# A change to a kernel

A Trainium2 kernel in Tile for eight cores. Each change is traced through the code before it is run; then its result is given, and at the end why.

## The inputs

From the reference program:

~~~python
kernel_name = 'mk_seq_postln_d1_jaxref_r8_254fb9'
_drawn_inputs = setup_float32
def setup_float32(seed: int=0):
    np.random.seed(seed)
    _w = jnp.asarray
    def _L0_attn_setup():
        import jax, jax.numpy as jnp
        import numpy as np
        NUM_HEADS = 16
        HIDDEN = 128
        HEAD = HIDDEN // NUM_HEADS
        key = jax.random.key(0)
        k1, k2 = jax.random.split(key)
        embeddings = jax.random.normal(k1, (4, 256, HIDDEN), dtype=jnp.float32)
        w_qkv = jax.random.normal(k2, (HIDDEN, 3 * HIDDEN), dtype=jnp.float32) * (1.0 / np.sqrt(HIDDEN))
        return {'embeddings': embeddings, 'w_qkv': w_qkv}
    _L0_attn_in = _L0_attn_setup()
    def _L0_ffn_setup():
        import jax, jax.numpy as jnp
        import numpy as np
        B, S, D = (2, 64, 128)
        E, K, I = (16, 8, 128)
        I_SH = 128
        ROUTE_SCALE = 2.826
        key = jax.random.key(0)
        ks = jax.random.split(key, 8)
        s = 0.02
        return {'x': jax.random.normal(ks[0], (B, S, D), dtype=jnp.float32), 'gate_w': jax.random.normal(ks[1], (E, D), dtype=jnp.float32) * s, 'expert_bias': jnp.zeros((E,), dtype=jnp.float32), 'w_gate': jax.random.normal(ks[2], (E, I, D), dtype=jnp.float32) * s, 'w_up': jax.random.normal(ks[3], (E, I, D), dtype=jnp.float32) * s, 'w_down': jax.random.normal(ks[4], (E, D, I), dtype=jnp.float32) * s, 'shared_gate_w': jax.random.normal(ks[5], (I_SH, D), dtype=jnp.float32) * s, 'shared_up_w': jax.random.normal(ks[6], (I_SH, D), dtype=jnp.float32) * s, 'shared_down_w': jax.random.normal(ks[7], (D, I_SH), dtype=jnp.float32) * s}
    _L0_ffn_in = _L0_ffn_setup()
    _d = {'L0_attn_embeddings': _L0_attn_in['embeddings'], 'L0_attn_w_qkv': _L0_attn_in['w_qkv'], 'L0_ffn_gate_w': _L0_ffn_in['gate_w'], 'L0_ffn_expert_bias': _L0_ffn_in['expert_bias'], 'L0_ffn_w_gate': _L0_ffn_in['w_gate'], 'L0_ffn_w_up': _L0_ffn_in['w_up'], 'L0_ffn_w_down': _L0_ffn_in['w_down'], 'L0_ffn_shared_gate_w': _L0_ffn_in['shared_gate_w'], 'L0_ffn_shared_up_w': _L0_ffn_in['shared_up_w'], 'L0_ffn_shared_down_w': _L0_ffn_in['shared_down_w']}
    _x0 = _d['L0_attn_embeddings']
    _d['L0_attn_embeddings'] = jax.random.normal(jax.random.fold_in(jax.random.key(0), 1), (8, 512, 128), dtype=_x0.dtype)
    del _x0
    return _d
def setup_float32(seed=0):
    import zlib
    import numpy as np
    out = dict(_drawn_inputs(seed))
    spreads = {'L0_ffn_expert_bias': (0.0, 0.8)}
    factors = {'L0_ffn_gate_w': 8.0,
     'L0_ffn_w_gate': 8.0,
     'L0_ffn_w_up': 8.0,
     'L0_ffn_w_down': 8.0,
     'L0_ffn_shared_gate_w': 8.0,
     'L0_ffn_shared_up_w': 8.0,
     'L0_ffn_shared_down_w': 8.0}
    for name, (base, spread) in spreads.items():
        noise = np.random.default_rng([zlib.crc32(name.encode()), seed]).standard_normal(out[name].shape)
        drawn = base * np.exp(spread * noise) if base else spread * noise
        out[name] = jnp.asarray(drawn.astype(out[name].dtype))
    for name, factor in factors.items():
        out[name] = (out[name] * factor).astype(out[name].dtype)
    return out
def setup_inputs():
    return {k: jnp.asarray(v).astype(jnp.bfloat16) for k, v in setup_float32(0).items()}
~~~

## The kernel

This version passes the check below.

~~~python
import numpy as np
import concourse.bass as bass
import concourse.tile as tile
from concourse import mybir
BF = mybir.dt.bfloat16
F32 = mybir.dt.float32
ALU = mybir.AluOpType
ACTF = mybir.ActivationFunctionType
ENG = mybir.EngineType
D = 128
NB = 4
H = 16
HD = 8
E = 16
NT = 32
SCALE = 1.0 / float(np.sqrt(128.0))
ROUTE_SCALE = 2.826
EPS = 1e-5
def input_shard_spec():
    return {"L0_attn_embeddings": (("core_a", "core_b", "hbm"), None, None)}
def kernel(tc, ins, outs):
    nc = tc.nc
    x_in = ins["L0_attn_embeddings"]
    out = outs[0]
    with (
        tc.sbuf_pool(name="const", bufs=1) as cp,
        tc.sbuf_pool(name="work", bufs=2) as wp,
        tc.sbuf_pool(name="pexp", bufs=4) as pp,
        tc.psum_pool(name="psS", bufs=2) as psS,
        tc.psum_pool(name="psC", bufs=2) as psC,
        tc.psum_pool(name="psM", bufs=2) as psM,
        tc.tile_pool(name="dram", bufs=1, space=bass.MemoryType.DRAM) as dp,
        tc.manual_schedule(),
    ):
        x_tok = cp.tile([128, NB, D], BF, name="x_tok")
        nc.sync.dma_start(out=x_tok[:], in_=x_in[0, :, :].rearrange("(p b) d -> p b d", b=NB))
        wqkv = cp.tile([128, 3 * D], BF, name="wqkv")
        nc.scalar.dma_start(out=wqkv[:], in_=ins["L0_attn_w_qkv"][:, :])
        nc.scalar.preload_act_table_set("exp_and_others")
        mask_np = np.zeros((128, H), np.float32)
        for p in range(128):
            mask_np[p, p // HD] = 1.0
        mask_t = nc.inline_tensor(mask_np, name="hmask")
        mask = cp.tile([128, H], F32, name="mask")
        nc.sync.dma_start(out=mask[:], in_=mask_t[:, :])
        wT = {nm: cp.tile([128, E + 1, 128], BF, name="wT" + nm) for nm in "ugd"}
        for nm, key, skey in (
            ("u", "L0_ffn_w_up", "L0_ffn_shared_up_w"),
            ("g", "L0_ffn_w_gate", "L0_ffn_shared_gate_w"),
            ("d", "L0_ffn_w_down", "L0_ffn_shared_down_w"),
        ):
            nc.sync.dma_start_transpose(out=wT[nm][:, 0:E, :].rearrange("p e i -> p (e i)"), in_=ins[key][:, :, :].rearrange("e i d -> (e i) d"))
            nc.sync.dma_start_transpose(out=wT[nm][:, E, :], in_=ins[skey][:, :])
        gw = cp.tile([16, D], BF, name="gw")
        nc.sync.dma_start(out=gw[:], in_=ins["L0_ffn_gate_w"][:, :])
        ebias16 = cp.tile([128, E], BF, name="ebias16")
        nc.sync.dma_start(out=ebias16[:], in_=ins["L0_ffn_expert_bias"][:].partition_broadcast(128))
        zt = cp.tile([128, 512], BF, name="zt")
        nc.vector.memset(zt[:], 0.0)
        idf = cp.tile([128, 128], F32, name="idf")
        idb = cp.tile([128, 128], BF, name="idb")
        mhalf = cp.tile([128, 1], F32, name="mhalf")
        nc.gpsimd.memset(idf[:], 1.0)
        nc.gpsimd.affine_select(
            out=idf[:], in_=idf[:], pattern=[[-1, 128]], compare_op=ALU.is_equal,
            fill=0.0, base=0, channel_multiplier=1,
        )
        nc.vector.tensor_copy(out=idb[:], in_=idf[:])
        nc.vector.memset(mhalf[:], -0.5)
        vaug = cp.tile([128, NB, H, HD + 1], BF, name="vaug")
        nc.vector.memset(vaug[:], 1.0)
        warm = psC.tile([128, 512], F32, tag="c", name="warm")
        for i in range(5):
            nc.tensor.matmul(warm[:], lhsT=zt[:, 0:128], rhs=zt[:], start=True, stop=True)
        xt_ps = psM.tile([128, 512], BF, tag="m", name="xt_ps")
        for b in range(NB):
            nc.tensor.transpose(xt_ps[:, b * 128:(b + 1) * 128], x_tok[:, b, :], idb[:])
        xT = cp.tile([128, 512], BF, name="xT")
        nc.vector.tensor_copy(out=xT[:], in_=xt_ps[:])
        q_ps = psM.tile([128, 512], F32, tag="m", name="q_ps")
        nc.tensor.matmul(q_ps[:, 0:128], lhsT=wqkv[:, 0:D], rhs=xT[:, 0:128], start=True, stop=True)
        k_ps = psC.tile([128, 512], F32, tag="c", name="k_ps")
        nc.tensor.matmul(k_ps[:], lhsT=wqkv[:, D:2 * D], rhs=xT[:], start=True, stop=True)
        q2_ps = psS.tile([128, 512], F32, tag="S", name="q2_ps")
        nc.tensor.matmul(q2_ps[:, 128:512], lhsT=wqkv[:, 0:D], rhs=xT[:, 128:512], start=True, stop=True)
        v_ps = psM.tile([128, NB, D], F32, tag="m", name="v_ps")
        for b in range(NB):
            nc.tensor.matmul(v_ps[:, b, :], lhsT=xT[:, b * 128:(b + 1) * 128], rhs=wqkv[:, 2 * D:3 * D], start=True, stop=True)
        kT = cp.tile([128, 512], BF, name="kT")
        qT = cp.tile([128, 512], BF, name="qT")
        kTm = [cp.tile([128, 512], BF, name=f"kTm{h}") for h in range(H)]
        nc.vector.tensor_copy(out=qT[:, 0:128], in_=q_ps[:, 0:128])
        nc.vector.tensor_scalar_mul(kTm[0][:], k_ps[:], mask[:, 0:1])
        nc.scalar.activation(kTm[1][:], k_ps[:], ACTF.Copy, scale=mask[:, 1:2])
        nc.scalar.activation(kT[:], k_ps[:], ACTF.Copy)
        POOLH = (7, 9, 11, 12, 13, 14, 15)
        def kmask(h):
            eng = nc.gpsimd if h in POOLH else nc.vector
            eng.tensor_scalar(kTm[h][:], kT[:], mask[:, h:h + 1], None, ALU.mult)
        for h in range(2, H):
            if h not in (8, 10):
                kmask(h)
        gwT = cp.tile([128, 16], F32, name="gwT")
        ebias = cp.tile([128, E], F32, name="ebias")
        x1 = [cp.tile([128, D], F32, name=f"x1_{b}") for b in range(NB)]
        x1T = [cp.tile([128, 128], BF, name=f"x1T{b}") for b in range(NB)]
        uc = [cp.tile([128, E + 1, 128], BF, name=f"uc{b}") for b in range(NB)]
        us = {b: cp.tile([128, E, 128], BF, name=f"us{b}") for b in (1, 2)}
        cb = [cp.tile([128, E, 128], BF, name=f"cb{b}") for b in range(NB)]
        SENDS = ((0, 1), (2,), (3,))
        mine = [cp.tile([128, len(g) * D], BF, name=f"mine{k}") for k, g in enumerate(SENDS)]
        every = [cp.tile([128, 8, len(g) * D], BF, name=f"every{k}") for k, g in enumerate(SENDS)]
        cdram = dp.tile([NB, E, 128], BF, name="cdram")
        wt_cur = {}
        def wt_tr(nm, e0, n, first, last, base, tot):
            if first:
                wt_cur["ps"] = psM.tile([128, tot, 128], BF, tag="m", name="wt_ps")
            ps = wt_cur["ps"]
            for i in range(n):
                nc.tensor.transpose(ps[:, e0 - base + i, :], raw[nm][:, e0 + i, :], idb[:])
            if last:
                nc.vector.tensor_copy(out=wT[nm][:, base:base + tot, :], in_=ps[:])
        S_tiles, P_tiles, ctxs = {}, {}, {}
        def emit_S(n):
            b, t = divmod(n, 8)
            S = psS.tile([128, 2, NB, 128], F32, tag="S", name="S")
            S_tiles[n] = S
            for ii in range(2):
                for kb in range(NB):
                    nc.tensor.matmul(
                        S[:, ii, kb, :], lhsT=kTm[2 * t + ii][:, kb * 128:(kb + 1) * 128],
                        rhs=qT[:, b * 128:(b + 1) * 128], start=True, stop=True,
                    )
        def emit_exp(n):
            P = pp.tile([128, 2, NB, 128], BF, tag="P", name="P")
            P_tiles[n] = P
            nc.scalar.activation(P[:], S_tiles[n][:], ACTF.Exp, scale=SCALE)
        def emit_ctx(n):
            b, t = divmod(n, 8)
            if t == 0:
                ctxs[b] = psC.tile([128, H, HD + 1], F32, tag="c", name="ctx")
            P = P_tiles.pop(n)
            for ii in range(2):
                for kb in range(NB):
                    nc.tensor.matmul(
                        ctxs[b][:, 2 * t + ii, :], lhsT=P[:, ii, kb, :], rhs=vaug[:, kb, 2 * t + ii, :],
                        start=(t == 0 and ii == 0 and kb == 0),
                        stop=(t == 7 and ii == 1 and kb == NB - 1),
                        skip_group_check=True,
                    )
        st_ = {}
        def rstd_of(mv):
            ve = wp.tile([128, 1], F32, tag="ve", name="ve")
            nc.gpsimd.tensor_scalar(ve[:], mv[:, 1:2], EPS, None, ALU.add)
            r = wp.tile([128, 1], F32, tag="r", name="rstd")
            nc.gpsimd.tensor_tensor(r[:], ve[:], mhalf[:], ALU.pow)
            return r
        def ln1_a(b):
            ctx = ctxs[b]
            rec = wp.tile([128, H], F32, tag="rec", name="rec")
            nc.vector.reciprocal(rec[:], ctx[:, :, HD])
            at = wp.tile([128, H, HD], F32, tag="at", name="at")
            nc.vector.tensor_tensor(at[:], ctx[:, :, 0:HD], rec[:].unsqueeze(2).broadcast_to([128, H, HD]), ALU.mult)
            y = wp.tile([128, D], F32, tag="y", name="y")
            nc.vector.tensor_tensor(y[:], at[:].rearrange("p h d -> p (h d)"), x_tok[:, b, :], ALU.add)
            st = wp.tile([128, 6], F32, tag="st", name="st")
            nc.vector.bn_stats(st[:], y[:])
            mv = wp.tile([128, 2], F32, tag="mv", name="mv")
            nc.vector.bn_aggr(mv[:], st[:])
            r = rstd_of(mv)
            st_[b] = dict(y=y, mv=mv, r=r)
        def ln1_b(b):
            s = st_[b]
            eng = nc.vector if b == 3 else nc.gpsimd
            eng.tensor_scalar(x1[b][:], s["y"][:], s["mv"][:, 0:1], s["r"][:], ALU.subtract, ALU.mult)
        def ln1_c(b):
            xp = psM.tile([128, 128], F32, tag="m", name="xp")
            nc.tensor.transpose(xp[:], x1[b][:], idf[:])
            x1Tf = wp.tile([128, 128], F32, tag="x1Tf", name="x1Tf")
            nc.vector.tensor_copy(out=x1Tf[:], in_=xp[:])
            if b == 3:
                nc.vector.tensor_copy(out=x1T[b][:], in_=xp[:])
            else:
                nc.gpsimd.tensor_copy(out=x1T[b][:], in_=x1Tf[:])
            st_[b]["x1Tf"] = x1Tf
        def gate_a(b):
            gp = psM.tile([128, E], F32, tag="m", name="gp")
            nc.tensor.matmul(gp[:], lhsT=st_[b]["x1Tf"][:], rhs=gwT[:], start=True, stop=True)
            st_[b]["gp"] = gp
        def gate_b(b, silu):
            gp = st_[b]["gp"]
            s = wp.tile([128, E], F32, tag="s", name="s")
            ex = wp.tile([128, E], F32, tag="ex", name="ex")
            e1 = wp.tile([128, E], F32, tag="e1", name="e1")
            if not silu:
                nc.scalar.activation(ex[:], gp[:], ACTF.Exp, scale=-1.0)
                nc.vector.tensor_scalar_add(e1[:], ex[:], 1.0)
                nc.vector.reciprocal(s[:], e1[:])
            else:
                nc.vector.tensor_scalar_add(e1[:], gp[:], 1e-12)
                nc.scalar.activation(ex[:], e1[:], ACTF.Silu)
                rg = wp.tile([128, E], F32, tag="rg", name="rg")
                nc.vector.reciprocal(rg[:], e1[:])
                nc.vector.tensor_tensor(s[:], ex[:], rg[:], ALU.mult)
            sel = wp.tile([128, E], F32, tag="sel", name="sel")
            nc.vector.tensor_tensor(sel[:], s[:], ebias[:], ALU.add)
            m8 = wp.tile([128, 8], F32, tag="m8", name="m8")
            nc.vector.max(m8[:], sel[:])
            rep = wp.tile([128, E], F32, tag="rep", name="rep")
            nc.vector.match_replace(rep[:], m8[:], sel[:], -3.0e38)
            w = wp.tile([128, E], F32, tag="w", name="w")
            sw = wp.tile([128, 1], F32, tag="sw", name="sw")
            nc.vector.scalar_tensor_tensor(w[:], rep[:], -2.9e38, s[:], ALU.is_lt, ALU.mult, accum_out=sw[:])
            rs = wp.tile([128, 1], F32, tag="rs", name="rs")
            nc.vector.reciprocal(rs[:], sw[:])
            c = wp.tile([128, E], BF, tag="c", name="c")
            nc.vector.tensor_scalar(c[:], w[:], rs[:], ROUTE_SCALE, ALU.mult, ALU.mult)
            st_[b]["c"] = c
        def gate_c(b):
            ct = psM.tile([16, 128], BF, tag="m", name="ct")
            nc.tensor.transpose(ct[:], st_[b]["c"][:], idb[:])
            cT = wp.tile([16, 128], BF, tag="cT", name="cT")
            nc.vector.tensor_copy(out=cT[:], in_=ct[:])
            nc.sync.dma_start(out=cdram[b, :, :], in_=cT[:])
            nc.sync.dma_start(
                out=cb[b][:], in_=cdram[b, :, :].rearrange("e t -> (e t)").partition_broadcast(128)
            )
        def up_mm(b, e0):
            n = 4 if e0 < E else 1
            ps = psM.tile([128, n, 128], F32, tag="m", name="u_ps")
            for i in range(n):
                nc.tensor.matmul(ps[:, i, :], lhsT=wT["u"][:, e0 + i, :], rhs=x1T[b][:], start=True, stop=True)
            return ps
        def up(b, e0):
            ps = up_mm(b, e0)
            if e0 == E:
                nc.vector.tensor_copy(out=uc[b][:, E:E + 1, :], in_=ps[:])
            elif b in us:
                nc.vector.tensor_copy(out=us[b][:, e0:e0 + 4, :], in_=ps[:])
            else:
                nc.vector.tensor_tensor(uc[b][:, e0:e0 + 4, :], ps[:], cb[b][:, e0:e0 + 4, :], ALU.mult)
        def ucmul(b, e0, n, eng):
            eng.tensor_tensor(uc[b][:, e0:e0 + n, :], us[b][:, e0:e0 + n, :], cb[b][:, e0:e0 + n, :], ALU.mult)
        def gwt():
            gw_ps = psM.tile([128, 16], BF, tag="m", name="gw_ps")
            nc.tensor.transpose(gw_ps[:], gw[:], idb[0:16, 0:16])
            nc.vector.tensor_copy(out=gwT[:], in_=gw_ps[:])
            nc.vector.tensor_copy(out=ebias[:], in_=ebias16[:])
        fill = {n: [] for n in range(NT + 1)}
        fill[0].append(lambda: (kmask(8), nc.vector.tensor_copy(out=qT[:, 128:512], in_=q2_ps[:, 128:512])))
        fill[1].append(lambda: kmask(10))
        fill[8].insert(0, gwt)
        def at_step(n, f):
            fill[min(n, NT)].append(f)
        for b in range(3):
            n0 = 8 * (b + 1)
            at_step(n0, lambda b=b: (ln1_a(b), ln1_b(b)))
            at_step(n0 + 3, lambda b=b: ln1_c(b))
            at_step(n0 + 4, lambda b=b: gate_a(b))
            at_step(n0 + 5, lambda b=b: gate_b(b, False))
            if b < 2:
                at_step(n0 + 8, lambda b=b: gate_c(b))
        for k, e0 in enumerate((0, 4, 8, 12, 16)):
            at_step((20, 21, 22, 23, 24)[k], lambda e0=e0: up(1, e0))
            at_step((25, 26, 27, 28, 29)[k], lambda e0=e0: up(0, e0))
        at_step(30, lambda: up(2, 0))
        at_step(31, lambda: (up(2, 4), ucmul(1, 0, 4, nc.gpsimd), ucmul(1, 4, 4, nc.gpsimd)))
        FF = []
        for b in range(NB):
            FF += [(b, 0, 8), (b, 8, 8), (b, 16, 1)]
        g_t, sg_t, h_t, y_t = {}, {}, {}, {}
        def emit_g(m):
            b, e0, n = FF[m]
            if n == 8:
                g = psS.tile([128, n, 128], F32, tag="S", name="g")
            else:
                g = psM.tile([128, n, 128], F32, tag="m", name="g1")
            for i in range(n):
                nc.tensor.matmul(g[:, i, :], lhsT=wT["g"][:, e0 + i, :], rhs=x1T[b][:], start=True, stop=True)
            g_t[m] = g
        def emit_silu(m):
            b, e0, n = FF[m]
            sg = wp.tile([128, n, 128], BF, tag=f"sg{n}", name="sg", bufs=3)
            nc.scalar.activation(sg[:], g_t[m][:], ACTF.Silu)
            sg_t[m] = sg
        def emit_h(m):
            b, e0, n = FF[m]
            h = wp.tile([128, n, 128], BF, tag=f"h{n}", name="h")
            nc.vector.tensor_tensor(h[:], sg_t[m][:], uc[b][:, e0:e0 + n, :], ALU.mult)
            h_t[m] = h
        def emit_d(m):
            b, e0, n = FF[m]
            if e0 == 0:
                y_t[b] = psC.tile([128, D], F32, tag="c", name="yp")
            for i in range(n):
                e = e0 + i
                nc.tensor.matmul(y_t[b][:], lhsT=h_t[m][:, i, :], rhs=wT["d"][:, e, :], start=(e == 0), stop=False)
            if n == 1:
                nc.tensor.matmul(y_t[b][:], lhsT=idf[:], rhs=x1[b][:], start=False, stop=True)
        def ln2(b):
            z = y_t[b]
            st = wp.tile([128, 6], F32, tag="st", name="st2")
            nc.vector.bn_stats(st[:], z[:])
            mv = wp.tile([128, 2], F32, tag="mv", name="mv2")
            nc.vector.bn_aggr(mv[:], st[:])
            st_[b] = dict(mv=mv, r=rstd_of(mv))
        def ln2_b(b):
            mv, r = st_[b]["mv"], st_[b]["r"]
            k = [i for i, g in enumerate(SENDS) if b in g][0]
            j = SENDS[k].index(b)
            nc.vector.tensor_scalar(mine[k][:, j * D:(j + 1) * D], y_t[b][:], mv[:, 0:1], r[:], ALU.subtract, ALU.mult)
        cb3 = {}
        def gate_c3():
            pass
        def h3(e0):
            m = 9 if e0 < 8 else 10
            ps = up_mm(3, e0)
            o = e0 % 8
            hp = wp.tile([128, 4, 128], BF, tag="hp", name="hp")
            nc.vector.tensor_tensor(hp[:], sg_t[m][:, o:o + 4, :], ps[:], ALU.mult)
            cbp = psM.tile([128, 4, 128], BF, tag="m", name="cbp")
            for i in range(4):
                c = st_[3]["c"]
                nc.tensor.transpose(cbp[:, i, :], c[:, e0 + i:e0 + i + 1].broadcast_to([128, 128]), idb[:])
            if o == 0:
                h_t[m] = wp.tile([128, 8, 128], BF, tag="h8", name="h")
            nc.vector.tensor_tensor(h_t[m][:, o:o + 4, :], hp[:], cbp[:], ALU.mult)
            if e0 == 0:
                y_t[3] = psC.tile([128, D], F32, tag="c", name="yp")
            for i in range(4):
                e = e0 + i
                nc.tensor.matmul(y_t[3][:], lhsT=h_t[m][:, o + i, :], rhs=wT["d"][:, e, :], start=(e == 0), stop=False)
        emit_S(0)
        for n in range(NT):
            emit_exp(n)
            if n == 0:
                nc.vector.tensor_copy(
                    out=vaug[:, :, :, 0:HD], in_=v_ps[:].rearrange("p b (h d) -> p b h d", h=H)
                )
            if n + 1 < NT:
                emit_S(n + 1)
            else:
                emit_g(0)
            if n >= 1:
                emit_ctx(n - 1)
            for f in fill[n]:
                f()
        emit_ctx(NT - 1)
        ln1_a(3)
        emit_silu(0)
        emit_g(1)
        up(2, 8)
        up(2, 12)
        ln1_b(3)
        ln1_c(3)
        gate_c(2)
        emit_silu(1)
        emit_g(2)
        gate_a(3)
        emit_silu(2)
        emit_h(0)
        gate_b(3, True)
        emit_d(0)
        emit_g(3)
        emit_g(4)
        emit_silu(3)
        up(2, 16)
        ucmul(1, 8, 4, nc.gpsimd)
        ucmul(1, 12, 4, nc.gpsimd)
        gate_c3()
        emit_h(1)
        emit_d(1)
        emit_silu(4)
        emit_h(2)
        emit_g(5)
        emit_d(2)
        emit_silu(5)
        emit_h(3)
        emit_g(6)
        emit_d(3)
        ln2(0)
        emit_silu(6)
        emit_h(4)
        emit_g(7)
        emit_d(4)
        emit_h(5)
        emit_d(5)
        ln2_b(0)
        emit_silu(7)
        emit_g(8)
        emit_silu(8)
        emit_g(9)
        emit_silu(9)
        ln2(1)
        ucmul(2, 0, 8, nc.vector)
        emit_h(6)
        emit_d(6)
        ln2_b(1)
        ucmul(2, 8, 8, nc.vector)
        emit_h(7)
        emit_d(7)
        emit_g(10)
        emit_silu(10)
        emit_h(8)
        emit_d(8)
        up(3, 16)
        emit_g(11)
        emit_silu(11)
        h3(0)
        h3(4)
        ln2(2)
        h3(8)
        h3(12)
        ln2_b(2)
        emit_h(11)
        emit_d(11)
        ln2(3)
        ln2_b(3)
        with tc.collective(replica_groups=[list(range(8))], shared_outs=[e[:] for e in every], sems=3) as cc:
            for k, g in enumerate(SENDS):
                recv = cc.sems[k]
                inc = cc.remote_dma_broadcast_einops(every[k][:], mine[k][:], remote_sem=recv, repeat="R p f -> S p R f")
                cc.wait_inc(recv, inc, acquire=[every[k][:]])
        ov = out.rearrange("r (p b) d -> p r b d", b=NB)
        for k, g in enumerate(SENDS):
            for half in range(2):
                eng = nc.sync if half == 0 else nc.scalar
                rs = slice(4 * half, 4 * half + 4)
                eng.dma_start(
                    out=ov[:, rs, g[0]:g[0] + len(g), :],
                    in_=every[k][:, rs, :].rearrange("p r (b d) -> p r b d", d=D),
                )
~~~

## The check

Each version is built for the chip and then run in the instruction-level simulator with its race detector on. The run must end, and the outputs must be finite and agree with the reference within bounds. A version can fail by a data race, a semaphore race, a deadlock, NaN or inf, wrong values, a read of memory that it has not written, or a refusal by the build. The simulator fills memory that was never written with NaN and refuses most reads of bytes that still belong to an earlier tile. Tile gives a tile its slot at its first write; tiles of one tag take their slots in the order in which the code first writes them, while other ready work may be reordered; a deadlock over slots is found when the kernel is built.

## Change 1, to the kernel above

~~~diff
--- before.py
+++ after.py
@@ -6,7 +6,6 @@
 F32 = mybir.dt.float32
 ALU = mybir.AluOpType
 ACTF = mybir.ActivationFunctionType
-ENG = mybir.EngineType
 D = 128
 NB = 4
 H = 16
@@ -16,6 +15,7 @@
 SCALE = 1.0 / float(np.sqrt(128.0))
 ROUTE_SCALE = 2.826
 EPS = 1e-5
+SENDS = ((0, 1), (2,), (3,))
 def input_shard_spec():
     return {"L0_attn_embeddings": (("core_a", "core_b", "hbm"), None, None)}
 def kernel(tc, ins, outs):
@@ -32,30 +32,36 @@
         tc.tile_pool(name="dram", bufs=1, space=bass.MemoryType.DRAM) as dp,
         tc.manual_schedule(),
     ):
-        x_tok = cp.tile([128, NB, D], BF, name="x_tok")
-        nc.sync.dma_start(out=x_tok[:], in_=x_in[0, :, :].rearrange("(p b) d -> p b d", b=NB))
+        xT = cp.tile([128, 512], BF, name="xT")
+        nc.sync.dma_start_transpose(out=xT[:], in_=x_in[0, :, :])
         wqkv = cp.tile([128, 3 * D], BF, name="wqkv")
         nc.scalar.dma_start(out=wqkv[:], in_=ins["L0_attn_w_qkv"][:, :])
-        nc.scalar.preload_act_table_set("exp_and_others")
         mask_np = np.zeros((128, H), np.float32)
         for p in range(128):
             mask_np[p, p // HD] = 1.0
         mask_t = nc.inline_tensor(mask_np, name="hmask")
         mask = cp.tile([128, H], F32, name="mask")
-        nc.sync.dma_start(out=mask[:], in_=mask_t[:, :])
+        nc.scalar.dma_start(out=mask[:], in_=mask_t[:, :])
+        nc.scalar.preload_act_table_set("exp_and_others")
+        x_tok = cp.tile([128, NB, D], BF, name="x_tok")
+        gw = cp.tile([16, D], BF, name="gw")
+        ebias16 = cp.tile([128, E], BF, name="ebias16")
         wT = {nm: cp.tile([128, E + 1, 128], BF, name="wT" + nm) for nm in "ugd"}
         for nm, key, skey in (
             ("u", "L0_ffn_w_up", "L0_ffn_shared_up_w"),
             ("g", "L0_ffn_w_gate", "L0_ffn_shared_gate_w"),
             ("d", "L0_ffn_w_down", "L0_ffn_shared_down_w"),
         ):
-            nc.sync.dma_start_transpose(out=wT[nm][:, 0:E, :].rearrange("p e i -> p (e i)"), in_=ins[key][:, :, :].rearrange("e i d -> (e i) d"))
+            nc.sync.dma_start_transpose(
+                out=wT[nm][:, 0:E, :].rearrange("p e i -> p (e i)"),
+                in_=ins[key][:, :, :].rearrange("e i d -> (e i) d"),
+            )
             nc.sync.dma_start_transpose(out=wT[nm][:, E, :], in_=ins[skey][:, :])
-        gw = cp.tile([16, D], BF, name="gw")
-        nc.sync.dma_start(out=gw[:], in_=ins["L0_ffn_gate_w"][:, :])
-        ebias16 = cp.tile([128, E], BF, name="ebias16")
-        nc.sync.dma_start(out=ebias16[:], in_=ins["L0_ffn_expert_bias"][:].partition_broadcast(128))
-        zt = cp.tile([128, 512], BF, name="zt")
+            if nm == "u":
+                nc.sync.dma_start(out=x_tok[:], in_=x_in[0, :, :].rearrange("(b p) d -> p b d", p=128))
+                nc.sync.dma_start(out=gw[:], in_=ins["L0_ffn_gate_w"][:, :])
+                nc.sync.dma_start(out=ebias16[:], in_=ins["L0_ffn_expert_bias"][:].partition_broadcast(128))
+        zt = cp.tile([128, 128], BF, name="zt")
         nc.vector.memset(zt[:], 0.0)
         idf = cp.tile([128, 128], F32, name="idf")
         idb = cp.tile([128, 128], BF, name="idb")
@@ -69,19 +75,16 @@
         nc.vector.memset(mhalf[:], -0.5)
         vaug = cp.tile([128, NB, H, HD + 1], BF, name="vaug")
         nc.vector.memset(vaug[:], 1.0)
-        warm = psC.tile([128, 512], F32, tag="c", name="warm")
-        for i in range(5):
-            nc.tensor.matmul(warm[:], lhsT=zt[:, 0:128], rhs=zt[:], start=True, stop=True)
-        xt_ps = psM.tile([128, 512], BF, tag="m", name="xt_ps")
-        for b in range(NB):
-            nc.tensor.transpose(xt_ps[:, b * 128:(b + 1) * 128], x_tok[:, b, :], idb[:])
-        xT = cp.tile([128, 512], BF, name="xT")
-        nc.vector.tensor_copy(out=xT[:], in_=xt_ps[:])
-        q_ps = psM.tile([128, 512], F32, tag="m", name="q_ps")
+        warm = psM.tile([128, 128], F32, tag="m", name="warm")
+        def warmup(n):
+            for i in range(n):
+                nc.tensor.matmul(warm[:], lhsT=zt[:], rhs=zt[:], start=True, stop=True)
+        warmup(20)
+        q_ps = psC.tile([128, 512], F32, tag="c", name="q_ps")
         nc.tensor.matmul(q_ps[:, 0:128], lhsT=wqkv[:, 0:D], rhs=xT[:, 0:128], start=True, stop=True)
-        k_ps = psC.tile([128, 512], F32, tag="c", name="k_ps")
+        k_ps = psS.tile([128, 512], F32, tag="S", name="k_ps")
         nc.tensor.matmul(k_ps[:], lhsT=wqkv[:, D:2 * D], rhs=xT[:], start=True, stop=True)
-        q2_ps = psS.tile([128, 512], F32, tag="S", name="q2_ps")
+        q2_ps = psC.tile([128, 512], F32, tag="c", name="q2_ps")
         nc.tensor.matmul(q2_ps[:, 128:512], lhsT=wqkv[:, 0:D], rhs=xT[:, 128:512], start=True, stop=True)
         v_ps = psM.tile([128, NB, D], F32, tag="m", name="v_ps")
         for b in range(NB):
@@ -93,35 +96,21 @@
         nc.vector.tensor_scalar_mul(kTm[0][:], k_ps[:], mask[:, 0:1])
         nc.scalar.activation(kTm[1][:], k_ps[:], ACTF.Copy, scale=mask[:, 1:2])
         nc.scalar.activation(kT[:], k_ps[:], ACTF.Copy)
-        POOLH = (7, 9, 11, 12, 13, 14, 15)
         def kmask(h):
-            eng = nc.gpsimd if h in POOLH else nc.vector
+            eng = nc.gpsimd if h >= 13 else nc.vector
             eng.tensor_scalar(kTm[h][:], kT[:], mask[:, h:h + 1], None, ALU.mult)
-        for h in range(2, H):
-            if h not in (8, 10):
-                kmask(h)
         gwT = cp.tile([128, 16], F32, name="gwT")
         ebias = cp.tile([128, E], F32, name="ebias")
         x1 = [cp.tile([128, D], F32, name=f"x1_{b}") for b in range(NB)]
-        x1T = [cp.tile([128, 128], BF, name=f"x1T{b}") for b in range(NB)]
-        uc = [cp.tile([128, E + 1, 128], BF, name=f"uc{b}") for b in range(NB)]
+        x1T = cp.tile([128, 512], BF, name="x1T")
+        uc = [cp.tile([128, E, 128], BF, name=f"uc{b}") for b in range(3)]
         us = {b: cp.tile([128, E, 128], BF, name=f"us{b}") for b in (1, 2)}
-        cb = [cp.tile([128, E, 128], BF, name=f"cb{b}") for b in range(NB)]
-        SENDS = ((0, 1), (2,), (3,))
+        cb = [cp.tile([128, E, 128], BF, name=f"cb{b}") for b in range(2)]
         mine = [cp.tile([128, len(g) * D], BF, name=f"mine{k}") for k, g in enumerate(SENDS)]
         every = [cp.tile([128, 8, len(g) * D], BF, name=f"every{k}") for k, g in enumerate(SENDS)]
-        cdram = dp.tile([NB, E, 128], BF, name="cdram")
-        wt_cur = {}
-        def wt_tr(nm, e0, n, first, last, base, tot):
-            if first:
-                wt_cur["ps"] = psM.tile([128, tot, 128], BF, tag="m", name="wt_ps")
-            ps = wt_cur["ps"]
-            for i in range(n):
-                nc.tensor.transpose(ps[:, e0 - base + i, :], raw[nm][:, e0 + i, :], idb[:])
-            if last:
-                nc.vector.tensor_copy(out=wT[nm][:, base:base + tot, :], in_=ps[:])
+        cdram = dp.tile([2, E, 128], BF, name="cdram")
         S_tiles, P_tiles, ctxs = {}, {}, {}
-        def emit_S(n):
+        def emit_S(n, gap=0):
             b, t = divmod(n, 8)
             S = psS.tile([128, 2, NB, 128], F32, tag="S", name="S")
             S_tiles[n] = S
@@ -131,6 +120,8 @@
                         S[:, ii, kb, :], lhsT=kTm[2 * t + ii][:, kb * 128:(kb + 1) * 128],
                         rhs=qT[:, b * 128:(b + 1) * 128], start=True, stop=True,
                     )
+                if ii == 0:
+                    warmup(gap)
         def emit_exp(n):
             P = pp.tile([128, 2, NB, 128], BF, tag="P", name="P")
             P_tiles[n] = P
@@ -171,17 +162,13 @@
             st_[b] = dict(y=y, mv=mv, r=r)
         def ln1_b(b):
             s = st_[b]
-            eng = nc.vector if b == 3 else nc.gpsimd
-            eng.tensor_scalar(x1[b][:], s["y"][:], s["mv"][:, 0:1], s["r"][:], ALU.subtract, ALU.mult)
+            nc.vector.tensor_scalar(x1[b][:], s["y"][:], s["mv"][:, 0:1], s["r"][:], ALU.subtract, ALU.mult)
         def ln1_c(b):
             xp = psM.tile([128, 128], F32, tag="m", name="xp")
             nc.tensor.transpose(xp[:], x1[b][:], idf[:])
             x1Tf = wp.tile([128, 128], F32, tag="x1Tf", name="x1Tf")
+            nc.vector.tensor_copy(out=x1T[:, b * 128:(b + 1) * 128], in_=xp[:])
             nc.vector.tensor_copy(out=x1Tf[:], in_=xp[:])
-            if b == 3:
-                nc.vector.tensor_copy(out=x1T[b][:], in_=xp[:])
-            else:
-                nc.gpsimd.tensor_copy(out=x1T[b][:], in_=x1Tf[:])
             st_[b]["x1Tf"] = x1Tf
         def gate_a(b):
             gp = psM.tile([128, E], F32, tag="m", name="gp")
@@ -216,7 +203,7 @@
             c = wp.tile([128, E], BF, tag="c", name="c")
             nc.vector.tensor_scalar(c[:], w[:], rs[:], ROUTE_SCALE, ALU.mult, ALU.mult)
             st_[b]["c"] = c
-        def gate_c(b):
+        def gate_dma(b):
             ct = psM.tile([16, 128], BF, tag="m", name="ct")
             nc.tensor.transpose(ct[:], st_[b]["c"][:], idb[:])
             cT = wp.tile([16, 128], BF, tag="cT", name="cT")
@@ -225,33 +212,43 @@
             nc.sync.dma_start(
                 out=cb[b][:], in_=cdram[b, :, :].rearrange("e t -> (e t)").partition_broadcast(128)
             )
-        def up_mm(b, e0):
-            n = 4 if e0 < E else 1
-            ps = psM.tile([128, n, 128], F32, tag="m", name="u_ps")
+        def gate_pe(b, half):
+            cbp = psM.tile([128, 8, 128], BF, tag="m", name="cbp")
+            c = st_[b]["c"]
+            for i in range(8):
+                e = 8 * half + i
+                nc.tensor.transpose(cbp[:, i, :], c[:, e:e + 1].broadcast_to([128, 128]), idb[:])
+            return cbp
+        def up_mm(b, e0, n, pool, tag):
+            ps = pool.tile([128, n, 128], F32, tag=tag, name="u_ps")
             for i in range(n):
-                nc.tensor.matmul(ps[:, i, :], lhsT=wT["u"][:, e0 + i, :], rhs=x1T[b][:], start=True, stop=True)
+                nc.tensor.matmul(
+                    ps[:, i, :], lhsT=wT["u"][:, e0 + i, :], rhs=x1T[:, b * 128:(b + 1) * 128], start=True, stop=True
+                )
             return ps
         def up(b, e0):
-            ps = up_mm(b, e0)
-            if e0 == E:
-                nc.vector.tensor_copy(out=uc[b][:, E:E + 1, :], in_=ps[:])
-            elif b in us:
+            ps = up_mm(b, e0, 4, psM, "m")
+            if b in us:
                 nc.vector.tensor_copy(out=us[b][:, e0:e0 + 4, :], in_=ps[:])
             else:
                 nc.vector.tensor_tensor(uc[b][:, e0:e0 + 4, :], ps[:], cb[b][:, e0:e0 + 4, :], ALU.mult)
         def ucmul(b, e0, n, eng):
             eng.tensor_tensor(uc[b][:, e0:e0 + n, :], us[b][:, e0:e0 + n, :], cb[b][:, e0:e0 + n, :], ALU.mult)
+        uss = cp.tile([128, 384], BF, name="uss")
+        def up_s():
+            ps = psM.tile([128, 384], F32, tag="m", name="us_ps")
+            nc.tensor.matmul(ps[:], lhsT=wT["u"][:, E, :], rhs=x1T[:, 0:384], start=True, stop=True)
+            nc.vector.tensor_copy(out=uss[:], in_=ps[:])
         def gwt():
             gw_ps = psM.tile([128, 16], BF, tag="m", name="gw_ps")
             nc.tensor.transpose(gw_ps[:], gw[:], idb[0:16, 0:16])
             nc.vector.tensor_copy(out=gwT[:], in_=gw_ps[:])
             nc.vector.tensor_copy(out=ebias[:], in_=ebias16[:])
         fill = {n: [] for n in range(NT + 1)}
-        fill[0].append(lambda: (kmask(8), nc.vector.tensor_copy(out=qT[:, 128:512], in_=q2_ps[:, 128:512])))
-        fill[1].append(lambda: kmask(10))
-        fill[8].insert(0, gwt)
+        fill[0].append(lambda: nc.vector.tensor_copy(out=qT[:, 128:512], in_=q2_ps[:, 128:512]))
+        fill[6].append(gwt)
         def at_step(n, f):
-            fill[min(n, NT)].append(f)
+            fill[n].append(f)
         for b in range(3):
             n0 = 8 * (b + 1)
             at_step(n0, lambda b=b: (ln1_a(b), ln1_b(b)))
@@ -259,86 +256,77 @@
             at_step(n0 + 4, lambda b=b: gate_a(b))
             at_step(n0 + 5, lambda b=b: gate_b(b, False))
             if b < 2:
-                at_step(n0 + 8, lambda b=b: gate_c(b))
-        for k, e0 in enumerate((0, 4, 8, 12, 16)):
-            at_step((20, 21, 22, 23, 24)[k], lambda e0=e0: up(1, e0))
-            at_step((25, 26, 27, 28, 29)[k], lambda e0=e0: up(0, e0))
-        at_step(30, lambda: up(2, 0))
-        at_step(31, lambda: (up(2, 4), ucmul(1, 0, 4, nc.gpsimd), ucmul(1, 4, 4, nc.gpsimd)))
-        FF = []
-        for b in range(NB):
-            FF += [(b, 0, 8), (b, 8, 8), (b, 16, 1)]
+                at_step(n0 + 8, lambda b=b: gate_dma(b))
+        for k, e0 in enumerate((0, 4, 8, 12)):
+            at_step((20, 21, 22, 23)[k], lambda e0=e0: up(1, e0))
+            at_step((23, 24, 25, 26)[k], lambda e0=e0: up(0, e0))
+            at_step((28, 29, 30, 30)[k], lambda e0=e0: up(2, e0))
+        at_step(31, up_s)
+        at_step(31, lambda: ucmul(1, 0, 8, nc.gpsimd))
+        FF = [(b, e0) for b in range(NB) for e0 in (0, 8)]
         g_t, sg_t, h_t, y_t = {}, {}, {}, {}
         def emit_g(m):
-            b, e0, n = FF[m]
-            if n == 8:
-                g = psS.tile([128, n, 128], F32, tag="S", name="g")
-            else:
-                g = psM.tile([128, n, 128], F32, tag="m", name="g1")
-            for i in range(n):
-                nc.tensor.matmul(g[:, i, :], lhsT=wT["g"][:, e0 + i, :], rhs=x1T[b][:], start=True, stop=True)
+            b, e0 = FF[m]
+            g = psS.tile([128, 8, 128], F32, tag="S", name="g")
+            for i in range(8):
+                nc.tensor.matmul(g[:, i, :], lhsT=wT["g"][:, e0 + i, :], rhs=x1T[:, b * 128:(b + 1) * 128], start=True, stop=True)
             g_t[m] = g
         def emit_silu(m):
-            b, e0, n = FF[m]
-            sg = wp.tile([128, n, 128], BF, tag=f"sg{n}", name="sg", bufs=3)
+            sg = wp.tile([128, 8, 128], BF, tag="sg8", name="sg", bufs=4)
             nc.scalar.activation(sg[:], g_t[m][:], ACTF.Silu)
             sg_t[m] = sg
-        def emit_h(m):
-            b, e0, n = FF[m]
-            h = wp.tile([128, n, 128], BF, tag=f"h{n}", name="h")
-            nc.vector.tensor_tensor(h[:], sg_t[m][:], uc[b][:, e0:e0 + n, :], ALU.mult)
+        def emit_h(m, eng):
+            b, e0 = FF[m]
+            h = wp.tile([128, 8, 128], BF, tag="h8", name="h", bufs=4)
+            eng.tensor_tensor(h[:], sg_t[m][:], uc[b][:, e0:e0 + 8, :], ALU.mult)
             h_t[m] = h
         def emit_d(m):
-            b, e0, n = FF[m]
+            b, e0 = FF[m]
             if e0 == 0:
                 y_t[b] = psC.tile([128, D], F32, tag="c", name="yp")
-            for i in range(n):
-                e = e0 + i
-                nc.tensor.matmul(y_t[b][:], lhsT=h_t[m][:, i, :], rhs=wT["d"][:, e, :], start=(e == 0), stop=False)
-            if n == 1:
-                nc.tensor.matmul(y_t[b][:], lhsT=idf[:], rhs=x1[b][:], start=False, stop=True)
+                nc.tensor.matmul(y_t[b][:], lhsT=idf[:], rhs=x1[b][:], start=True, stop=False)
+            for i in range(8):
+                nc.tensor.matmul(y_t[b][:], lhsT=h_t[m][:, i, :], rhs=wT["d"][:, e0 + i, :], start=False, stop=False)
+        hs = cp.tile([128, 512], BF, name="hs")
+        def emit_ds(b, stop=True):
+            nc.tensor.matmul(y_t[b][:], lhsT=hs[:, b * 128:(b + 1) * 128], rhs=wT["d"][:, E, :], start=False, stop=stop)
+        def gs_mm(lo, hi):
+            ps = psM.tile([128, hi - lo], F32, tag="m", name="gs_ps")
+            nc.tensor.matmul(ps[:], lhsT=wT["g"][:, E, :], rhs=x1T[:, lo:hi], start=True, stop=True)
+            return ps
         def ln2(b):
             z = y_t[b]
             st = wp.tile([128, 6], F32, tag="st", name="st2")
             nc.vector.bn_stats(st[:], z[:])
             mv = wp.tile([128, 2], F32, tag="mv", name="mv2")
             nc.vector.bn_aggr(mv[:], st[:])
-            st_[b] = dict(mv=mv, r=rstd_of(mv))
+            r = rstd_of(mv)
+            st_[b] = dict(mv=mv, r=r)
+            if b < 3:
+                nmr = wp.tile([128, 1], F32, tag="nmr", name="nmr")
+                nc.gpsimd.tensor_scalar(nmr[:], mv[:, 0:1], r[:], -1.0, ALU.mult, ALU.mult)
+                st_[b]["nmr"] = nmr
         def ln2_b(b):
-            mv, r = st_[b]["mv"], st_[b]["r"]
             k = [i for i, g in enumerate(SENDS) if b in g][0]
             j = SENDS[k].index(b)
-            nc.vector.tensor_scalar(mine[k][:, j * D:(j + 1) * D], y_t[b][:], mv[:, 0:1], r[:], ALU.subtract, ALU.mult)
-        cb3 = {}
-        def gate_c3():
-            pass
-        def h3(e0):
-            m = 9 if e0 < 8 else 10
-            ps = up_mm(3, e0)
-            o = e0 % 8
-            hp = wp.tile([128, 4, 128], BF, tag="hp", name="hp")
-            nc.vector.tensor_tensor(hp[:], sg_t[m][:, o:o + 4, :], ps[:], ALU.mult)
-            cbp = psM.tile([128, 4, 128], BF, tag="m", name="cbp")
-            for i in range(4):
-                c = st_[3]["c"]
-                nc.tensor.transpose(cbp[:, i, :], c[:, e0 + i:e0 + i + 1].broadcast_to([128, 128]), idb[:])
-            if o == 0:
-                h_t[m] = wp.tile([128, 8, 128], BF, tag="h8", name="h")
-            nc.vector.tensor_tensor(h_t[m][:, o:o + 4, :], hp[:], cbp[:], ALU.mult)
-            if e0 == 0:
-                y_t[3] = psC.tile([128, D], F32, tag="c", name="yp")
-            for i in range(4):
-                e = e0 + i
-                nc.tensor.matmul(y_t[3][:], lhsT=h_t[m][:, o + i, :], rhs=wT["d"][:, e, :], start=(e == 0), stop=False)
-        emit_S(0)
+            dst = mine[k][:, j * D:(j + 1) * D]
+            if b < 3:
+                nc.scalar.activation(dst, y_t[b][:], ACTF.Identity, bias=st_[b]["nmr"][:], scale=st_[b]["r"][:])
+            else:
+                nc.vector.tensor_scalar(dst, y_t[b][:], st_[b]["mv"][:, 0:1], st_[b]["r"][:], ALU.subtract, ALU.mult)
+        emit_S(0, gap=4)
         for n in range(NT):
             emit_exp(n)
             if n == 0:
+                for h in range(2, 6):
+                    kmask(h)
                 nc.vector.tensor_copy(
                     out=vaug[:, :, :, 0:HD], in_=v_ps[:].rearrange("p b (h d) -> p b h d", h=H)
                 )
+                for h in range(6, H):
+                    kmask(h)
             if n + 1 < NT:
-                emit_S(n + 1)
+                emit_S(n + 1, gap=4 if n == 0 else 0)
             else:
                 emit_g(0)
             if n >= 1:
@@ -347,86 +335,82 @@
                 f()
         emit_ctx(NT - 1)
         ln1_a(3)
+        cbp = [gate_pe(2, 0), gate_pe(2, 1)]
+        for k in range(2):
+            nc.vector.tensor_tensor(uc[2][:, 8 * k:8 * k + 8, :], us[2][:, 8 * k:8 * k + 8, :], cbp[k][:], ALU.mult)
         emit_silu(0)
         emit_g(1)
-        up(2, 8)
-        up(2, 12)
+        emit_silu(1)
         ln1_b(3)
+        gs = gs_mm(0, 384)
+        emit_g(2)
         ln1_c(3)
-        gate_c(2)
-        emit_silu(1)
-        emit_g(2)
+        sgs = cp.tile([128, 512], BF, name="sgs")
+        nc.scalar.activation(sgs[:, 0:384], gs[:], ACTF.Silu)
+        emit_silu(2)
         gate_a(3)
-        emit_silu(2)
-        emit_h(0)
+        emit_g(3)
+        emit_h(0, nc.gpsimd)
+        emit_h(1, nc.vector)
         gate_b(3, True)
+        emit_silu(3)
+        ucmul(1, 8, 8, nc.gpsimd)
+        nc.vector.tensor_tensor(hs[:, 0:384], sgs[:, 0:384], uss[:], ALU.mult)
         emit_d(0)
-        emit_g(3)
+        emit_d(1)
+        emit_ds(0)
         emit_g(4)
-        emit_silu(3)
-        up(2, 16)
-        ucmul(1, 8, 4, nc.gpsimd)
-        ucmul(1, 12, 4, nc.gpsimd)
-        gate_c3()
-        emit_h(1)
-        emit_d(1)
         emit_silu(4)
-        emit_h(2)
+        emit_h(2, nc.vector)
+        emit_h(3, nc.vector)
+        cbp = [gate_pe(3, 0), gate_pe(3, 1)]
         emit_g(5)
+        emit_silu(5)
         emit_d(2)
-        emit_silu(5)
-        emit_h(3)
+        emit_d(3)
+        emit_ds(1)
+        ln2(0)
         emit_g(6)
-        emit_d(3)
-        ln2(0)
         emit_silu(6)
-        emit_h(4)
+        emit_h(4, nc.vector)
+        emit_h(5, nc.vector)
+        ln2(1)
         emit_g(7)
+        emit_silu(7)
         emit_d(4)
-        emit_h(5)
         emit_d(5)
+        emit_ds(2)
         ln2_b(0)
-        emit_silu(7)
-        emit_g(8)
-        emit_silu(8)
-        emit_g(9)
-        emit_silu(9)
-        ln2(1)
-        ucmul(2, 0, 8, nc.vector)
-        emit_h(6)
-        emit_d(6)
         ln2_b(1)
-        ucmul(2, 8, 8, nc.vector)
-        emit_h(7)
-        emit_d(7)
-        emit_g(10)
-        emit_silu(10)
-        emit_h(8)
-        emit_d(8)
-        up(3, 16)
-        emit_g(11)
-        emit_silu(11)
-        h3(0)
-        h3(4)
+        u3 = [up_mm(3, 0, 8, psS, "S")]
+        s3 = psM.tile([128, 2, 128], F32, tag="m", name="s3")
+        nc.tensor.matmul(s3[:, 0, :], lhsT=wT["g"][:, E, :], rhs=x1T[:, 384:512], start=True, stop=True)
+        nc.tensor.matmul(s3[:, 1, :], lhsT=wT["u"][:, E, :], rhs=x1T[:, 384:512], start=True, stop=True)
+        nc.scalar.activation(sgs[:, 384:512], s3[:, 0, :], ACTF.Silu)
+        u3.append(up_mm(3, 8, 8, psS, "S"))
         ln2(2)
-        h3(8)
-        h3(12)
+        for k in range(2):
+            hp = wp.tile([128, 8, 128], BF, tag="hp", name="hp")
+            nc.vector.tensor_tensor(hp[:], sg_t[6 + k][:], u3[k][:], ALU.mult)
+            if k == 0:
+                nc.vector.tensor_tensor(hs[:, 384:512], sgs[:, 384:512], s3[:, 1, :], ALU.mult)
+            h = wp.tile([128, 8, 128], BF, tag="h8", name="h", bufs=4)
+            nc.vector.tensor_tensor(h[:], hp[:], cbp[k][:], ALU.mult)
+            h_t[6 + k] = h
+            emit_d(6 + k)
+            if k == 0:
+                emit_ds(3, stop=False)
         ln2_b(2)
-        emit_h(11)
-        emit_d(11)
         ln2(3)
         ln2_b(3)
         with tc.collective(replica_groups=[list(range(8))], shared_outs=[e[:] for e in every], sems=3) as cc:
             for k, g in enumerate(SENDS):
-                recv = cc.sems[k]
-                inc = cc.remote_dma_broadcast_einops(every[k][:], mine[k][:], remote_sem=recv, repeat="R p f -> S p R f")
-                cc.wait_inc(recv, inc, acquire=[every[k][:]])
-        ov = out.rearrange("r (p b) d -> p r b d", b=NB)
+                inc = cc.remote_dma_broadcast_einops(every[k][:], mine[k][:], remote_sem=cc.sems[k], repeat="R p f -> S p R f")
+                cc.wait_inc(cc.sems[k], inc, acquire=[every[k][:]])
+        ov = out.rearrange("r (b p) d -> p r b d", p=128)
         for k, g in enumerate(SENDS):
             for half in range(2):
                 eng = nc.sync if half == 0 else nc.scalar
                 rs = slice(4 * half, 4 * half + 4)
-                eng.dma_start(
-                    out=ov[:, rs, g[0]:g[0] + len(g), :],
-                    in_=every[k][:, rs, :].rearrange("p r (b d) -> p r b d", d=D),
-                )
+                for j, b in enumerate(g):
+                    eng.dma_start(out=ov[:, rs, b, :], in_=every[k][:, rs, j * D:(j + 1) * D])
~~~

### Trace

1. The diff, hunk by hunk.
- `ENG` is dropped and `SENDS` becomes a global.
- `xT` comes from `dma_start_transpose`. `x_tok` is loaded as `(b p)`, and the mask load moves to the ACT queue.
- `zt` shrinks to 128 columns. `warm` moves to psM tag "m", `q_ps` and `q2_ps` to psC "c", and `k_ps` to psS "S".
- `kmask` calls move into step n == 0, with GpSimd taking h >= 13.
- `x1T` becomes one [128, 512] tile. `uc` has 3 tiles, and `cb` and `cdram` have 2 each.
- `gate_pe` broadcasts gates into psM tiles `cbp`. `uss`, `hs` and `sgs` are new.
- The FF list loses its shared-expert entries. `sg8` and `h8` get 4 bufs. y starts with the `idf` matmul.
- `ln2_b` goes to ACT for b < 3.
- The tail is reordered, with `u3` in psS and `s3` in psM.
- The output is written as `(b p)`.

2. Token order. `xT[:, b*128:(b+1)*128]` now holds tokens 128b to 128b+127. `x_tok` and `ov` use the same `(b p)` order. `v_ps[:, b]` and `kT` block kb come from the same columns of `xT`, so keys and values match. The transpose input is [512, 128] bf16 on sync, the same queue as the other transposes, and its destination is SBUF. The DMA page of the Trainium skill allows that form, since all transposes here are one stream. Closed.

3. Early PSUM. psS is 2 × 4 KiB, psC 2 × 2 KiB and psM 2 × 2 KiB, which is 16 KiB in all. In psS, `k_ps` takes one slot, S(0) the other, and S(1) needs the readers of `k_ps` (`kTm[0]`, `kTm[1]`, `kT`), all emitted earlier. In psC, `q_ps` and `q2_ps` fill both slots. ctx0 waits for the first `qT` copy, and ctx1 at n = 9 waits for the copy in `fill[0]`. In psM, `warm` and `v_ps` fill both. The last write to `warm` is in `emit_S(1, gap=4)`, and the next tile is `gw_ps` at n = 6. Closed.

4. Writers before readers in the loop. `emit_S(1)` reads `kTm[2]` and `kTm[3]`, written by `kmask` before it in trip 0. `kTm[15]` is first read by S(7). `qT[:, 128:]` is read from S(8). `up(1, 0)` at 20 follows `ln1_c(1)` at 19. `up(0, 0)` at 23 follows `gate_dma(0)` at 16. `up(2, 0)` at 28 follows `ln1_c(2)` at 27. `up_s` at 31 reads columns 0:384, all written. `ucmul(1, 0, 8)` at 31 follows `gate_dma(1)` at 24. No unwritten read.

5. New operands. `uc[2]` takes `us` from SBUF and `cbp` from PSUM, hence one PSUM input. `hp`, `hs` for block 3 and `h` for block 3 each have one PSUM input as well. GpSimd's `emit_h(0)`, `ucmul` and `nmr` touch SBUF only. The ACT Identity takes [128, 1] scale and bias: (y − mean)·r = r·y − mean·r, and `nmr` is mean·r·(−1). Legal and right.

6. The y accumulation. For b = 3 the order is `idf` with start=True, the eight matmuls of d(6), `emit_ds(3, stop=False)`, then the eight of d(7), all stop=False. Does an unclosed group matter? The PSUM page of the Trainium skill says `last_mm` has no observable effect and allows a synchronised read of a partial sum. The sum itself is complete: x1, 16 experts and the shared one. Whether the builder checks for an unclosed group is not shown, so no fault is rested on it.

7. psC in the tail. `emit_d(4)` first writes the third yp while yp0 and yp1 are live, since `ln2_b(0)` and `ln2_b(1)` follow in the text. Is that a cycle? PE waits for `ln2_b(0)` on ACT. Ahead of it on ACT stands silu(7), needing g(7), which PE issues before d(4). `ln2(0)` on DVE needs only y0. So ACT reaches `ln2_b(0)` without d(4). Closed. y3 in d(6) waits for `ln2_b(1)`, earlier in the text.

8. SBUF rotation. With 4 `sg8` bufs, silu(4) needs h(0) or h(1) and silu(7) needs h(3), all earlier. With 4 `h8` bufs, h(4) needs d(0) and the h of m = 6 needs d(2), both earlier. `nmr` of block 2 needs `ln2_b(0)`, earlier. Closed.

9. psM in the tail, tag "m", two slots:
- `us_ps`, copied to `uss`.
- `cbp(2,0)` and `cbp(2,1)`, read by the two `uc[2]` multiplies right after.
- `gs`, read by the ACT Silu into `sgs[:, 0:384]`.
- `xp`, copied twice by DVE.
- `gp` of block 3, read in `gate_b(3, True)`.
- `cbp = [gate_pe(3, 0), gate_pe(3, 1)]`: after xp and gp are free, these two hold both slots. Their only reader is `h[:], hp[:], cbp[k][:]` in the last loop.
- `s3 = psM.tile([128, 2, 128], F32, tag="m", name="s3")`: a third tile.

Who frees a slot for `s3`? Only the DVE multiply on `cbp[0]` at k = 0, or on `cbp[1]` at k = 1.

10. DVE order around that multiply. In trip k = 0 the queue holds `hp` (from `sg_t[6]` and `u3[0]`), then `hs[:, 384:512], sgs[:, 384:512], s3[:, 1, :]`, then `h` = hp × `cbp[0]`. The first needs `u3[0]`, which PE issues before `s3`, so it runs. The second needs `s3` and also `sgs[:, 384:512]`, an ACT Silu of `s3[:, 0, :]`. `s3` needs a slot, and the slot needs the third instruction, which stands behind the second on DVE. The cycle is PE `s3` → release of `cbp[0]` → DVE `h` → DVE `hs` → PE `s3`. `cbp[1]` is freed later still.

11. Could reordering break it? The data dependences alone have no cycle: `h` at k = 0 needs only `hp` and `cbp[0]`, so a scheduler free to lift it over `hs` would get through. The kernel runs under `tc.manual_schedule()`, whose body is not printed. Its name and the hand-placed fills point to each engine keeping the written order. Under that reading the cycle holds. Unlike step 7, the wait here runs through one engine's own queue.

12. Remaining places. The broadcast sends still cover `mine[0..2]`, with `ln2_b` for all four blocks before them. `every[k][:, rs, j*D:(j+1)*D]` goes to `ov[:, rs, b, :]`, both [128, 4, 128]. SBUF shrinks overall through the dropped `uc[3]` and two `cb` tiles. Closed.

13. Weighing. The unclosed group of step 6 changes no value by the chip's rules. The slot cycle of steps 9 and 10 depends on no timing, only on whether DVE keeps its written order. It would be met first, at build, when `s3` finds no slot. The forecast is a deadlock, with the doubt that ready work on DVE may be lifted.

Verdict before the run: it deadlocks (chance of passing: 37 in 100).

### Result

The version deadlocked.

~~~text
concourse.bass_interp.DeadlockException: Deadlock detected!
Tile s3_1352 (needed by I-1353, InstMatmult from kernel.py::387) is waiting for a slot of tag 'm' of pool 'psM' (bufs=2); all of that tag's slots are held by cbp_1228, cbp_1237.
If the tiles on a line above must be live at the same time, raise bufs= for their tag or give some of them another tag.
Core 0, ins I-1354, InstMatmult from kernel.py::388 deadlocked waiting for instruction I-1353, InstMatmult from kernel.py::387 to start in instruction I-1354
Core 0, ins I-1355, InstActivation from kernel.py::389 deadlocked waiting for instruction I-1354, InstMatmult from kernel.py::388 to complete in instruction I-1355
Core 0, ins I-1355, InstActivation from kernel.py::389 deadlocked waiting for instruction I-1353, InstMatmult from kernel.py::387 to complete in instruction I-1355
Core 0, ins I-1357, InstMatmult from kernel.py::225 deadlocked waiting for instruction I-1354, InstMatmult from kernel.py::388 to start in instruction I-1357
Core 0, ins I-1358, InstMatmult from kernel.py::225 deadlocked waiting for instruction I-1357, InstMatmult from kernel.py::225 to start in instruction I-1358
Core 0, ins I-1359, InstMatmult from kernel.py::225 deadlocked waiting for instruction I-1358, InstMatmult from kernel.py::225 to start in instruction I-1359
Core 0, ins I-1360, InstMatmult from kernel.py::225 deadlocked waiting for instruction I-1357, InstMatmult from /opt
~~~

## Trying a fix

Steps 9 and 10 found it: `cbp_1228` and `cbp_1237` are `gate_pe(3, 0)` and `gate_pe(3, 1)` in `psM` tag `m`; `s3_1352` is the third tile, first written by I-1353. The repair must let DVE release `cbp[0]` before it waits for `s3`.

~~~diff
--- before.py
+++ after.py
@@ -393,8 +393,8 @@
             hp = wp.tile([128, 8, 128], BF, tag="hp", name="hp")
             nc.vector.tensor_tensor(hp[:], sg_t[6 + k][:], u3[k][:], ALU.mult)
+            h = wp.tile([128, 8, 128], BF, tag="h8", name="h", bufs=4)
+            nc.vector.tensor_tensor(h[:], hp[:], cbp[k][:], ALU.mult)
             if k == 0:
                 nc.vector.tensor_tensor(hs[:, 384:512], sgs[:, 384:512], s3[:, 1, :], ALU.mult)
-            h = wp.tile([128, 8, 128], BF, tag="h8", name="h", bufs=4)
-            nc.vector.tensor_tensor(h[:], hp[:], cbp[k][:], ALU.mult)
             h_t[6 + k] = h
             emit_d(6 + k)
~~~

`hp` needs only `sg_t[6]` and `u3[0]`, which PE writes before `s3`. The moved `h` then frees `cbp[0]`, `s3` gets its slot, and `hs` and `u3[1]` follow. `hs` still precedes `emit_ds(3, stop=False)`. No space is added. The open risk is what the deadlock hid: values and races over the whole kernel, and block 3's group, which no matmul closes with `stop=True` before `bn_stats` reads it. Chance of passing: 77 in 100.

The patched version stopped with an error in the simulator.

~~~text
concourse.bass_interp.WorkerFailure: Worker process crashed during simulation: 1 (exit code 1), 2 (exit code 1), 3 (exit code 1), 4 (exit code 1), 5 (exit code 1), 6 (exit code 1), 7 (exit code 1), 8 (exit code 1)
Worker 1 raised RuntimeError: Attempt to read from psum tensor yp_1380 but that data is in the middle of an accumulation group.
(The other workers' errors are in this exception's `raised`, and on stderr.)
~~~

### A second try, on top of the first

The slot deadlock is gone, so the first cause held, and a second fault that it hid now shows. Worker 1 reports a read of `yp_1380` in the middle of an accumulation group; the other workers' texts are left out. The tile is likely block 3's `yp`. Its group opens with the `idf` matmul, `start=True`. The matmuls of `emit_d(6)`, `emit_ds(3, stop=False)` and those of `emit_d(7)` follow, all with `stop=False`, and then `ln2(3)` reads it through `bn_stats`. Blocks 0 to 2 end with `emit_ds(b)`, whose default is `stop=True`. Block 3 takes the shared expert early, so the change left its group without an end. A repair can mark the last matmul in issue order, which is i = 7 of `emit_d(7)`; marking `emit_ds(3)` would close the group before `emit_d(7)`.

~~~diff
--- before.py
+++ after.py
@@ -287,5 +287,5 @@
                 nc.tensor.matmul(y_t[b][:], lhsT=idf[:], rhs=x1[b][:], start=True, stop=False)
             for i in range(8):
-                nc.tensor.matmul(y_t[b][:], lhsT=h_t[m][:, i, :], rhs=wT["d"][:, e0 + i, :], start=False, stop=False)
+                nc.tensor.matmul(y_t[b][:], lhsT=h_t[m][:, i, :], rhs=wT["d"][:, e0 + i, :], start=False, stop=(m == 7 and i == 7))
         hs = cp.tile([128, 512], BF, name="hs")
         def emit_ds(b, stop=True):
~~~

`emit_d(7)` is the last accumulation into block 3's tile, so its eighth matmul closes the group before `ln2(3)` reads it. For every other m the flag stays false, and `emit_ds` closes blocks 0 to 2 as before. No sum, slot or order changes. What remains open is the final part that no run has reached: block 3's values, the sends with their semaphores, and the output in `(b p)` order. Chance of passing: 88 in 100.

The patched version passed the check.

The pass confirms that the reordered DVE lines and the closed group clear the check; nothing was run on a chip. The patch cures the slot fault. By the chip's rules the `stop` edit changes no value, so that part answers only the simulator. PE's `s3` and `u3[1]` now wait for trip 0's `h`. "The repair must let DVE release" is too strong: writing and reading `s3` before the `gate_pe(3, …)` pair would also do.

## Why change 1 failed

A slot goes to a new tile only after the old tile's last reader, so, with no other slot free and each engine keeping the written order, that reader may not stand behind a reader of the new tile on one engine. Before the change `h3` read each `cbp` before the next tile of tag "m" was written.

The second fault has its own rule: for matmuls without `skip_group_check=True`, as those into `yp` are, the simulator refuses a read of PSUM data whose accumulation group is still open. Before the change block 3's group ended with the `idf` matmul of `emit_d(11)`, which had `stop=True`. The change moved that matmul to the front and placed the shared expert before `emit_d(7)`, so nothing closed the group. On the chip the flag has no such part: the PSUM page of the Trainium skill gives `last_mm` no observable effect and allows a synchronised read of a partial sum. By the chip's rules the sum would be the same with or without the stop.

On a chip. The build stops while the instructions are being ordered, so no program exists and nothing reaches a chip.

The trace in hindsight. Steps 9 and 10 decided it, and they hold. Step 11 was a reading of `tc.manual_schedule()`, whose body is not printed; the deadlock, and its end once two DVE lines changed places, agree with the written order being kept. Step 7 took the `yp` wait to be free of a cycle; the patched version keeps those lines and passes. Step 6 left open whether a group never closed is refused. The first try's run shows that the simulator refuses its read, so the failing version held a second fault, hidden by the deadlock. Step 13 weighed that group by the chip's rules alone, and the check asks for more.

To carry over. When tiles of a tag are made earlier and held for a late reader, count the tag's slots at each later tile of it, and check that the freeing read does not wait for the new tile, whether behind a reader of it on the same engine or through another engine's queue. When the matmuls of an accumulation group are reordered, check that the last one issued still carries the stop.
